# A change to a kernel

A Trainium2 kernel in raw Bass. Each change is traced through the code before it is run; then its result is given, and at the end why.

## The inputs

From the reference program:

~~~python
kernel_name = 'mk_seq_postln_d1_jaxref_r8_88e634'
~~~

The reference program's inputs, by name, type and shape:

~~~text
L0_attn_hidden_states: float32 [4, 512, 256]
L0_attn_Wq: float32 [256, 256]
L0_attn_Wk: float32 [256, 256]
L0_attn_Wv: float32 [256, 256]
L0_attn_Wb: float32 [256, 8]
L0_attn_conv_q: float32 [256, 4]
L0_attn_conv_k: float32 [256, 4]
L0_attn_conv_v: float32 [256, 4]
L0_attn_norm_w: float32 [32]
L0_attn_Wo: float32 [256, 256]
L0_ffn_Wr: float32 [256, 8]
L0_ffn_Wg: float32 [8, 256, 176]
L0_ffn_Wu: float32 [8, 256, 176]
L0_ffn_Wd: float32 [8, 176, 256]
~~~

## The kernel

This version passes the check below. Parts that the changes do not touch are left out, as marked.

~~~python
from contextlib import ExitStack
import concourse.bass as bass
from concourse import mybir
F32 = mybir.dt.float32
F32R = mybir.dt.float32r
F16 = mybir.dt.float16
I32 = mybir.dt.int32
ALU = mybir.AluOpType
ACT = mybir.ActivationFunctionType
AX = mybir.AxisListType
P = 128
B, T, D = 4, 512, 256
H, DH, TAPS = 8, 32, 4
HG, HL = 2, 4
C = 32
NC = T // C
G = HG * NC
KT = D // P
TT = T // P
E, I, TOP = 8, 176, 2
F = E * I
FT = F // P
# ... lines 23 to 28 left out
STEPS = TT * E + 5
# ... lines 30 to 32 left out
def blocks(ap):
    return ap.rearrange("p (g i) -> p g i", i=C)
def along(ap, n):
    return ap.unsqueeze(2).broadcast_to((ap.shape[0], ap.shape[1], n))
def build(nc, x, wq, wk, wv, wb, cq, ck, cv, norm_w, wo, wr, wg, wu, wd, out):
# ... lines 38 to 43 left out
    with ctx:
# ... lines 45 to 55 left out
        before = sb("before", [P, E, E])
        xT_hi, xT_lo = (sb(f"xT_{s}", [P, KT, T], F32R) for s in ("hi", "lo"))
        y = sb("y", [P, 3, HG * T])
        tok = sb("tok", [P, 3, G * C])
        big = sb("big", [P, 2 * G * C])
        bd1, bd2 = (sb(f"bd{j}", [P, 2, G, HL, C], F16) for j in (1, 2))
        halves = [sb(f"halves{j}", [P, 2, G * C], F16) for j in range(2)]
        R_h = sb("R_h", [P, 2, G, 2 * C], F16)
        zb = sb("zb", [P, G * C])
        R = sb("R", [P, G, 2 * C])
        A = sb("A", [P, C * C])
        X = sb("X", [P, C * C])
        beta, nbeta, th = sb("beta", [P, G]), sb("nbeta", [P, G]), sb("th", [P, G])
        ss, rs, rt = (sb(n, [P, 3 * G + HG]) for n in ("ss", "rs", "rt"))
        ri = sb("ri", [P, 3 * G + HG], I32)
        v_sum, v_beta, o_eps = sb("v_sum", [P, HG]), sb("v_beta", [P, G]), sb("o_eps", [P, HG])
# ... lines 72 to 85 left out
        v_scale = rs[:, 2 * G:2 * G + HG]
        so, ro, to, io = (a[:, 2 * G + HG:] for a in (ss, rs, rt, ri))
        kn, TTr, Mx, QeT = (tok[:, 0, :] for _ in range(4))
        qn, Qe = (tok[:, 1, :] for _ in range(2))
        knf, pt = (tok[:, 2, :] for _ in range(2))
# ... lines 91 to 100 left out
        Nst, PU = (big[:, j * G * C:(j + 1) * G * C].rearrange("p (g n) -> p g n", n=C) for j in range(2))
        on, sqo = big[:, 0:G * C], big[:, G * C:2 * G * C]
        x1 = xres
        WU_h = R[:].rearrange("p g n -> p (g n)").bitcast(F16).rearrange("p (s g n) -> p s g n", s=2, n=2 * C)
# ... lines 105 to 122 left out
        def loaded(j):
            return 16 * sum(2 if i < E else 1 for i in range(j % 2, j + 1, 2))
        BETWEEN = [range(0, 2), range(2, 6), range(6, 10), range(10, 14)]
        def earlier(b, k):
            return not isinstance(b, int) or b >= k
        TRANSPOSE_AT = {4: (0, 0), 7: (0, 1), 1: (1, 2)}
        EARLY = 2
        DOWN_AT = {6: (0, 0), 1: (1, 1), 3: (1, 2)}
        def due(table, n):
            t, e = divmod(n, E)
            if e in table and 0 <= t - table[e][0] < TT:
                return t - table[e][0], table[e][1]
            return None
        pa = ctx.enter_context(nc.psum_tensor("pa", [P, 4, BANK], F32))
        pg = [ctx.enter_context(nc.psum_tensor(f"pg{i}", [P, BANK], F32)) for i in range(2)]
        ph = ctx.enter_context(nc.psum_tensor("ph", [P, BANK], F32))
        py = ctx.enter_context(nc.psum_tensor("py", [P, BANK], F32))
        px = [ph, py]
        paf = pa[:].rearrange("p r n -> p (r n)")
        pa64 = paf.rearrange("p (g n) -> p g n", n=2 * C)
# ... lines 143 to 149 stand in the diff
            bdP_done inv_done mul_done TT_done bdT_done mm2_done wu_done mm4_done m_done n_done
            mm3_done qe_done pu_done mt_done bdM_done qet_done bdQe_done s_done rec_done o_ready
            otok_done sqo_done ro_done on_done of_done of_hi_done of_lo_done wo_ready x1_done pm_done down_done x2_done
            x2T_ready x2T_hi_done x2T_lo_done lg_ready lm_done exp_done cw_done
            gu_ready silu2_done h_done hT_ready hT_hi_done hT_lo_done y1_done out_ok
            setup roots_done quarter_done y_top_done pool_y_done pool_x_done dve_0 dve_p dve_a pool_a stats_done""".split()
        s = {n: sem(n) for n in names}
        PROJECT_AT = {1: 0, 2: 1, 3: 2, 4: 3, 5: 4, 6: 5, 8: 6}
        BETA_AT = 2
# ... lines 159 to 164 stand in the diff
        pool_prod = y[:, 1:3, :].rearrange("p j n -> p (j n)")
        x_top_prod = halves[0][:].rearrange("p s n -> p (s n)").bitcast(F32)
        S, Q = C // 2, C // 4
        def Y3(k, size):
            return Y[:, k * size * size:(k + 1) * size * size].rearrange("p (i j) -> p i j", j=size)
        def cube(buffer, at, rows, columns, depth):
            return buffer[:, at:at + rows * columns * depth].rearrange("p (i c j) -> p i c j", c=columns, j=depth)
        def multiply(eng, out4, left, right):
            k4 = out4.shape
            return eng.tensor_tensor(out4, left.unsqueeze(2).broadcast_to(k4), right.rearrange("p j c -> p c j").unsqueeze(1).broadcast_to(k4), ALU.mult)
        def y_cubes(buffer):
            return cube(buffer, 0, Q, Q, S), cube(buffer, Q * Q * S, Q, Q, Q)
        def y_products(eng, buffer, r0):
            left, right = y_cubes(buffer)
            rows = slice(S + r0, S + r0 + Q)
            return (multiply(eng, left, A3[:, rows, 0:S], X3[:, 0:S, 0:Q]),
                    multiply(eng, right, A3[:, rows, Q:S], X3[:, Q:S, Q:S]))
        def bank_of(n):
            return 1 + (n + 2) % 3
        def steps(step, first, last):
            if step:
                for n in range(first, last):
                    step(n)
# ... lines 188 to 190 left out
        def _(sp):
            def load_x(b):
                if b is not FIRST:
                    sp.wait_ge(s["rs_done"], b)
                sp.dma_start(xin[:], x[bass.ds(b, 1), :, :].rearrange("o (t p) n -> p (o t) n", p=P)).then_inc(s["ld_x"], 16)
            def load_res(b):
                if b is not LAST:
                    sp.wait_ge(s["sq_done"], 3 * (b + 2))
# ... lines 199 to 205 left out
            stage = big[:, 0:3 * KT * D].rearrange("p (t w n) -> p t w n", t=KT, w=3)
            for j, w in enumerate((wk, wq, wv)):
                sp.dma_start(stage[:, :, j, :], w.rearrange("(t p) n -> p t n", p=P)).then_inc(s["ld_w"], 16)
# ... lines 209 to 211 left out
            for q in range(HL):
# ... lines 213 to 216 left out
            for j, (hi, lo, src, n) in enumerate(PIECES):
                if j >= 2:
                    sp.wait_ge(s["stage_free"], j - 1)
                if j < E:
                    for half, w in enumerate(src):
                        sp.dma_start(slot(j)[:, :, half * I:(half + 1) * I], w.rearrange("(t p) n -> p t n", p=P)).then_inc(s[f"ld_slot{j % 2}"], 16)
                else:
                    sp.dma_start(slot(j), src.rearrange("(t p) n -> p t n", p=P)).then_inc(s[f"ld_slot{j % 2}"], 16)
                if j == 1:
                    load_x(1)
            load_res(0)
            load_x(2)
            with sp.Fori(1, B - 2) as b:
                load_res(b)
                load_x(b + 2)
                store(b - 1)
            for b in range(B - 2, B):
                load_res(b)
# ... lines 235 to 249 stand in the diff
                pe.matmul(dst, a_hi, b_hi, start=first, stop=False)
                pe.matmul(dst, a_hi, b_lo, start=False, stop=False)
                return pe.matmul(dst, a_lo, b_hi, start=False, stop=last)
            def three16(dst, bd, g, high, low):
                b_hi, b_lo = (bd[:, part, g, :, :].rearrange("p h i -> p (h i)") for part in range(2))
                pe.matmul(dst, b_hi, high, start=True, stop=False)
                pe.matmul(dst, b_hi, low, start=False, stop=False)
                return pe.matmul(dst, b_lo, high, start=False, stop=True)
            def x_transposes(b):
                pe.wait_ge(s["ld_x"], 16 * (b + 1))
                for k in range(KT):
                    for t in range(TT):
                        last = pe.transpose(pa[:, 1 + k, t * P:(t + 1) * P], xin[:, t, k * P:(k + 1) * P], ident[:])
                    last.then_inc(s["xT_ready"], 1)
            def projection(b, n):
                if n == 0:
# ... lines 266 to 268 left out
                for k in range(KT):
# ... lines 270 to 274 left out
                    last = three(pa[:, bank_of(n), :], a, c, xT_hi[:, k, :], xT_lo[:, k, :], k == 0, k == KT - 1)
                last.then_inc(s["proj_ready"], 1)
            def gram(b):
                if b is FIRST:
# ... lines 279 to 282 left out
                pe.wait_ge(s["bdK_done"], b + 1)
                pe.wait_ge(s["bdK_low"], b + 1)
                for g in range(G):
                    last = three16(pa64[:, g, :], bd1, g, rhs_h[0][:, g, :], rhs_h[1][:, g, :])
                last.then_inc(s["mm1_done"], 1)
            def solve(b, step, prepares):
                pe.wait_ge(s["R_lo"], b + 1)
                pe.wait_ge(s["A_done"], b + 1)
                pe.wait_ge(s["pt_done"], b + 1)
                pe.wait_ge(s["bdT_done"], b + 1)
                pe.wait_ge(s["bdT_low"], b + 1)
                for r in range(4):
                    for g in range(8 * r, 8 * r + 8):
                        last = three16(pa64[:, g, :], bd1, g, R_h[:, 0, g, :], R_h[:, 1, g, :])
                    last.then_inc(s["mm2_done"], 1)
                pe.wait_ge(s["bdKt_done"], b + 1)
                pe.wait_ge(s["bdKt_low"], b + 1)
                for r in range(4):
                    pe.wait_ge(s["wl_done"], 4 * b + r + 1)
                    for g in range(8 * r, 8 * r + 8):
                        last = three16(pa64[:, g, :], bd2, g, WU_h[:, 0, g, :], WU_h[:, 1, g, :])
                    last.then_inc(s["mm4_done"], 1)
                pe.wait_ge(s["bdP_done"], b + 1)
                pe.wait_ge(s["bdP_low"], b + 1)
                for r in range(4):
                    pe.wait_ge(s["m_done"], 4 * b + r + 1)
                    pe.wait_ge(s["n_done"], 4 * b + r + 1)
                    for g in range(8 * r, 8 * r + 8):
                        last = three16(pa64[:, g, :], bd2, g, WU_h[:, 0, g, :], WU_h[:, 1, g, :])
                    last.then_inc(s["mm3_done"], 1)
                steps(step, 20, 22)
# ... lines 314 to 317 left out
            def recurrence(b, step, prepares):
                pe.wait_ge(s["bdM_done"], b + 1)
                pe.wait_ge(s["bdM_low"], b + 1)
                for c in range(1, NC - 1):
                    pe.wait_ge(s["s_done"], (NC - 1) * b + c)
                    for hg in range(HG):
                        at = (c % 2) * HG * C + hg * C
                        last = three16(pa[:, 0, at:at + C], bd1, hg * NC + c, S_h[:, 0, hg, c, :], S_h[:, 1, hg, c, :])
                    last.then_inc(s["rec_done"], 1)
# ... lines 327 to 330 left out
            def outputs(b, prepares):
# ... lines 332 to 336 left out
                for hg in range(HG):
                    for c in range(NC):
                        last = three16(pa[:, 2 + hg, c * C:(c + 1) * C], bd2, hg * NC + c, S_h[:, 0, hg, c, :], S_h[:, 1, hg, c, :])
                    last.then_inc(s["o_ready"], 1)
            def out_projection(b):
                pe.wait_ge(s["otok_done"], HG * (b + 1))
                pe.wait_ge(s["of_lo_done"], b + 1)
                for t in range(TT):
                    for hg in range(HG):
                        at = hg * T + t * P
                        last = three(pa[:, t, 0:D], of_hi[:, at:at + P], of_lo[:, at:at + P], wo_hi[:, hg, :], wo_lo[:, hg, :], hg == 0, hg == HG - 1)
                    last.then_inc(s["wo_ready"], 1)
            def x2_transposes(b):
                pe.wait_ge(s["x2_done"], b + 1)
                for k in range(KT):
                    for t in range(TT):
                        last = pe.transpose(px[k][:, t * P:(t + 1) * P], x2[:, t, k * P:(k + 1) * P], ident[:])
                    last.then_inc(s["x2T_ready"], 1)
            def router(b):
                pe.wait_ge(s["x2T_lo_done"], KT * (b + 1))
                for t in range(TT):
                    for k in range(KT):
                        a, c = (w[:, k, t * P:(t + 1) * P] for w in (x2T_hi, x2T_lo))
                        last = three(ph[:, t * E:(t + 1) * E], a, c, wr_hi[:, k, :], wr_lo[:, k, :], k == 0, k == KT - 1)
                last.then_inc(s["lg_ready"], 1)
            def transposes(m, t, j):
# ... lines 363 to 366 left out
                for f in range(f0, f1):
                    last = pe.transpose(ph[:, (f - f0) * P:(f - f0 + 1) * P], h[:, f * P:(f + 1) * P], ident[:])
                last.then_inc(s["hT_ready"], 1)
            def down(m, t, j):
# ... lines 371 to 375 left out
                for f in range(f0, f1):
                    last = three(py[:, 0:D], hT_hi[:, at, f - f0, :], hT_lo[:, at, f - f0, :], wd_hi[:, f, :], wd_lo[:, f, :], f == 0, f == FT - 1)
                last.then_inc(s["down_done"], 1)
            def experts(m, n):
                t, e = divmod(n, E)
                if t < TT:
                    if n >= 2:
                        pe.wait_ge(s["h_done"], TT * E * m + n - 1)
                    for k in range(KT):
                        a, c = (w[:, k, t * P:(t + 1) * P] for w in (x2T_hi, x2T_lo))
                        last = three(pg[e % 2][:, 0:2 * I], a, c, gu_hi[:, k, e, :], gu_lo[:, k, e, :], k == 0, k == KT - 1)
                    last.then_inc(s["gu_ready"], 1)
# ... lines 388 to 391 left out
            def body(b, prepares, step):
                steps(step, EARLY, 20)
# ... lines 394 to 396 left out
                steps(step, TAIL, STEPS)
# ... lines 398 to 400 left out
                    gram(b + 1)
                router(b)
                if b is FIRST:
                    pe.wait_ge(s["split_ok"], 2)
                steps(lambda n: experts(b, n), 0, EARLY)
            pe.wait_ge(s["const_ok"], 1)
            pe.wait_ge(s["split_ok"], 1)
            x_transposes(0)
            for n in range(7):
                projection(0, n)
            gram(0)
            body(0, True, None)
            with pe.Fori(1, B - 1) as b:
                body(b, True, lambda n: experts(b - 1, n))
            body(B - 1, False, lambda n: experts(B - 2, n))
            for n in range(EARLY, STEPS):
# ... lines 417 to 427 stand in the diff
            def x_split(b):
                for k in range(KT):
                    act.wait_ge(s["xT_ready"], KT * b + k + 1)
                    act.activation(xT_hi[:, k, :], pa[:, 1 + k, :], ACT.Copy).then_inc(s["xT_hi_done"], 1)
            def taps_and_silu(b):
                act.wait_ge(s["proj_free"], 7 * b + 1)
                act.activation(blocks_of_beta(th), btr.rearrange("p (c r) -> p r c", r=C)[:, 0:HG, :], ACT.Tanh, scale=0.5).then_inc(s["th_done"], 1)
                for j in range(3):
                    for hg in range(HG):
                        n = HG * j + hg
                        act.wait_ge(s["proj_ready"], 7 * b + n + 2)
                        act.activation(y[:, j, hg * T:(hg + 1) * T], pa[:, bank_of(n + 1), :], ACT.Copy,
                                       scale=taps[:, j, hg, TAPS - 1:TAPS]).then_inc(s["tap_done"], 1)
                    if j:
                        silu(b, j - 1)
            def square(b, j):
                act.wait_ge(s["tok_done"], 3 * b + j + 1)
                if j < 2:
                    act.activation(sq[:, j * 1024:(j + 1) * 1024], tok[:, j, :], ACT.Square).then_inc(s["sq_done"], 1)
                else:
                    for hg in range(HG):
                        v = y[:, 2, hg * T:(hg + 1) * T]
                        last = act.activation(v, v, ACT.Square, accum_out=v_sum[:, hg:hg + 1])
                    last.then_inc(s["sq_done"], 1)
            def silu(b, j):
                act.wait_ge(s["proj_free"], 7 * b + 1 + HG * (j + 1))
                act.activation(y[:, j, :], y[:, j, :], ACT.Silu).then_inc(s["silu_done"], 1)
            def spread_k(b):
                act.wait_ge(s["knf_done"], b + 1)
                high(b, knf, 0, s["K_hi"])
                act.wait_ge(s["rhs1_done"], 2 * (b + 1))
                act.activation(rhs_h[0], rhs1, ACT.Copy).then_inc(s["rhs_hi"], 1)
# ... lines 460 to 467 stand in the diff
                act.activation(blocks(pt), pa64[:, :, C:2 * C], ACT.Copy).then_inc(s["pt_done"], 1)
            def high_p(b):
                act.wait_ge(s["bdKt_low"], b + 1)
                act.wait_ge(s["pm_done"], b + 1)
                high(b, pt, 1, s["P_hi"])
            def take_solved(b, step, prepares):
                act.wait_ge(s["TT_done"], b + 1)
                high(b, TTr, 0, s["T_hi"])
                spread(bd1, halves[0], s["bdT_done"], SHARE)
                steps(step, 18, 20)
                for r in range(4):
                    act.wait_ge(s["mm2_done"], 4 * b + r + 1)
                    act.activation(WU_h[:, 0, 8 * r:8 * r + 8, :], pa64[:, 8 * r:8 * r + 8, :], ACT.Copy).then_inc(s["wu_done"], 1)
                for r in range(4):
                    act.wait_ge(s["m_done"], 4 * b + r + 1)
                    act.activation(Nst[:, 8 * r:8 * r + 8, :], pa64[:, 8 * r:8 * r + 8, C:2 * C], ACT.Copy).then_inc(s["n_done"], 1)
                act.wait_ge(s["mm4_done"], 4 * (b + 1))
                spread(bd2, halves[1], s["bdP_done"], SHARE)
                act.wait_ge(s["mt_done"], b + 1)
                high(b, Mt, 0, s["M_hi"])
                spread(bd1, halves[0], s["bdM_done"])
# ... lines 489 to 491 left out
                steps(step, 20, 22)
# ... lines 493 to 496 left out
                spread(bd2, halves[1], s["bdQe_done"])
# ... lines 498 to 503 left out
            def x2_split(b):
                if b is not FIRST:
# ... lines 506 to 516 left out
                        act.wait_ge(s["h_done"], TT * E * m + n - 1)
                    act.wait_ge(s["gu_ready"], TT * E * m + n + 1)
                    act.activation(sg[:, e % 2, :], pg[e % 2][:, 0:I], ACT.Silu).then_inc(s["silu2_done"], 1)
                if due(TRANSPOSE_AT, n):
                    t, j = due(TRANSPOSE_AT, n)
                    f0, f1 = HT_CHUNKS[j]
                    k = NHT * t + j
                    if k >= 2:
                        act.wait_ge(s["down_done"], NHT * TT * m + k - 1)
                    act.wait_ge(s["hT_ready"], NHT * TT * m + k + 1)
                    act.activation(hT_hi[:, k % 2, 0:f1 - f0, :], ph[:, 0:(f1 - f0) * P].rearrange("p (f n) -> p f n", n=P), ACT.Copy).then_inc(s["hT_hi_done"], 1)
            def blocks_of_beta(ap):
                return ap[:].rearrange("p (r c) -> p r c", r=HG)
            act.wait_ge(s["zero_ok"], 1)
            def high_parts(part):
                for j in BETWEEN[part]:
# ... lines 533 to 539 stand in the diff
                    high_parts(1)
                    high_parts(2)
                take_solved(b, step, prepares)
                if prepares:
                    taps_and_silu(b + 1)
                steps(step, 22, 26)
                if prepares:
                    silu(b + 1, 2)
                steps(step, 26, 27)
                if prepares:
                    square(b + 1, 0)
                steps(step, 27, 28)
                if prepares:
                    square(b + 1, 1)
                steps(step, 28, TAIL + 1)
                if prepares:
                    square(b + 1, 2)
                steps(step, TAIL + 1, TAIL + 2)
                normalise_o(b)
                steps(step, TAIL + 2, 33)
                take_of(b)
                if step is None:
                    high_parts(3)
                steps(step, 33, STEPS)
                if prepares:
                    spread_k(b + 1)
                    high_k_tokens(b + 1)
                x2_split(b)
# ... lines 568 to 576 stand in the diff
            for j in range(3):
# ... lines 578 to 585 stand in the diff
                body(b, True, lambda n: experts(b - 1, n))
            body(B - 1, False, lambda n: experts(B - 2, n))
            for n in range(EARLY, STEPS):
                experts(B - 1, n)
        @block.gpsimd
        def _(pool):
            def low(b, src, k, before, done):
                pool.wait_ge(before, b + 1)
                pool.tensor_tensor(halves[k][:, 1, :], src, halves[k][:, 0, :], ALU.subtract).then_inc(done, 1)
            def low_starts(b):
                low(b, knf, 0, s["K_hi"], s["K_lo"])
                pool.wait_ge(s["rhs_hi"], b + 1)
                pool.tensor_tensor(rhs_h[1], rhs1, rhs_h[0], ALU.subtract).then_inc(s["rhs_lo"], 1)
                low(b, kn, 1, s["Kt_hi"], s["Kt_lo"])
                pool.wait_ge(s["R_hi"], b + 1)
                pool.tensor_tensor(R_h[:, 1, :, :], R[:], R_h[:, 0, :, :], ALU.subtract).then_inc(s["R_lo"], 1)
            def mask_p(b):
                pool.wait_ge(s["pt_done"], b + 1)
                pool.tensor_tensor(blocks(pt), blocks(pt), causal[:].unsqueeze(1).broadcast_to((P, G, C)), ALU.mult).then_inc(s["pm_done"], 1)
                low(b, pt, 1, s["P_hi"], s["P_lo"])
            def invert(b):
# ... lines 607 to 609 left out
                x_low = cube(prod, 0, Q, S, S)
                multiply(pool, x_low[:, :, :, 0:Q], X3[:, S + Q:C, S:S + Q], Y3(0, S)[:, 0:Q, :]).then_inc(s["pool_x_done"], 1)
# ... lines 612 to 614 left out
            def normalise_o(b):
                pool.wait_ge(s["roots_done"], b + 2)
                pool.tensor_tensor(blocks(on), blocks(otok), along(ro, C), ALU.mult).then_inc(s["on_done"], 1)
# ... lines 618 to 629 left out
            for q in range(HL):
                rows = slice(q * C, q * C + C)
                settled(pool.affine_select(out=causal[rows], in_=causal[rows], compare_op=ALU.is_ge, fill=0.0, base=0, pattern=[[1, C]], channel_multiplier=-1))
            settled(pool.memset(before[:], 1.0))
            pool.affine_select(out=before[:], in_=before[:], compare_op=ALU.is_gt, fill=0.0, base=0, pattern=[[1, E], [-1, E]], channel_multiplier=0).then_inc(s["const_ok"], 1)
            for bd in (bd1, bd2):
                pool.memset(bd[:].rearrange("p s g h i -> p (s g h i)").bitcast(F32), 0.0)
            settled(pool.memset(X[:], 0.0))
            pool.memset(X[:, ::C + 1], 1.0).then_inc(s["zero_ok"], 1)
            def low_parts(part):
                for j in BETWEEN[part]:
                    pool.wait_ge(s["mul_done"], j + 1)
                    pool.tensor_tensor(PIECES[j][1], slot(j), wide(PIECES[j][0]), ALU.subtract).then_inc(s["stage_free"], 1)
            def body(b, prepares, first=False):
                mask_p(b)
                if first:
                    low_parts(1)
                invert(b)
                if first:
# ... lines 649 to 659 stand in the diff
                    low_starts(b + 1)
            low_starts(0)
            low_parts(0)
            body(0, True, True)
            with pool.Fori(1, B - 1) as b:
                body(b, True)
            body(B - 1, False)
        @block.vector
        def _(dve):
            class Own:
                def __init__(self, semaphore, per_batch):
                    self.sem, self.per, self.n, self.b = semaphore, per_batch, 0, 0
                def begin(self, b, n=0):
                    self.b, self.n = b, n
                def __call__(self, ins):
                    self.n += 1
                    ins.then_inc(self.sem, 1)
                    return self.n
                def wait(self, k=None):
                    dve.wait_ge(self.sem, self.per * self.b + (self.n if k is None else k))
            own_p, own = Own(s["dve_p"], DVE_PREPARE), Own(s["dve_a"], DVE_MIX)
            def rsqrt(o, a, i, t, r, done=None):
# ... lines 682 to 685 left out
                o(dve.tensor_scalar(i, i, -1.0, MAGIC, ALU.mult, ALU.add))
                o.wait()
                o(dve.scalar_tensor_tensor(t, y, -0.5, y, ALU.mult, ALU.mult))
                o.wait()
                o(dve.tensor_tensor(t, t, a, ALU.mult))
                o.wait()
                o(dve.scalar_tensor_tensor(y, t, 1.5, y, ALU.add, ALU.mult))
                o.wait()
                o(dve.scalar_tensor_tensor(t, y, root, y, ALU.mult, ALU.mult))
                o.wait()
                o(dve.tensor_tensor(t, t, a, ALU.mult))
                o.wait()
                o(dve.scalar_tensor_tensor(t, t, -1.25 / root, t, ALU.add, ALU.mult))
                o.wait()
                ins = dve.scalar_tensor_tensor(r, t, 15.0 / 8.0, y, ALU.add, ALU.mult)
                if done:
                    ins.then_inc(done, 1)
# ... lines 703 to 705 left out
            def normalisers(o, rows):
# ... lines 707 to 711 left out
                o(dve.tensor_scalar(v, v, 1.0 / D, LN_EPS, ALU.mult, ALU.add))
                o(dve.scalar_tensor_tensor(m[:, :, 1], m[:, :, 1], 0.25, m[:, :, 1], ALU.mult, ALU.mult))
                o(dve.tensor_scalar(m[:, :, 0], m[:, :, 0], 0.5, None, ALU.mult))
# ... lines 715 to 718 left out
            def write_output(m):
                for t in range(TT):
                    ins = dve.tensor_scalar(yout[:, t, :], y1[:, t, :], mv[:, t, 0:1], ln_r[:, t:t + 1], ALU.subtract, ALU.mult)
                ins.then_inc(s["out_ok"], 1)
            def spread_low(b, dst, k, before, done):
                dve.wait_ge(before, b + 1)
                spread_blocks(dst, k, 1, 0, done)
            def spread_blocks(dst, k, part, first, done=None):
                for q in range(first, HL):
                    rows = slice(q * C, q * C + C)
                    last = dve.tensor_copy(dst[rows, part, :, q, :], blocks(halves[k][rows, part, :]))
                if done:
                    last.then_inc(done, 1)
# ... lines 732 to 739 left out
            def convolve(b, part):
# ... lines 741 to 747 left out
                ins = dve.scalar_tensor_tensor(at, pa[:, bank_of(n + 1), 0:T - shift], taps[:, j, hg, TAPS - 1 - shift:TAPS - shift], at, ALU.mult, ALU.add)
# ... lines 749 to 752 left out
                if n == 2 * HG - 1 and shift == TAPS - 1:
                    dve.wait_ge(s["th_done"], b + 1)
                    own_p(dve.tensor_scalar(beta[:], th[:], 0.5, 0.5, ALU.mult, ALU.add))
                    own_p(dve.tensor_scalar(nbeta[:], th[:], -0.5, -0.5, ALU.mult, ALU.add))
            def sum_squares(o, b):
                for j in range(2):
                    dve.wait_ge(s["sq_done"], 3 * b + j + 1)
                    o(dve.tensor_reduce(ss[:, j * G:(j + 1) * G], blocks(sq[:, j * 1024:(j + 1) * 1024]), AX.X, ALU.add))
                dve.wait_ge(s["sq_done"], 3 * b + 3)
                pairs = v_sum[:].unsqueeze(1).broadcast_to((P, C // HG, HG))
                o(dve.transpose(v_row[:], pairs))
                o.wait()
                o(dve.tensor_reduce(v_all[:], v_row[:], AX.X, ALU.add))
                o.wait()
                o(dve.transpose(v_row[:], v_all[:].broadcast_to((P, C))))
                o(dve.tensor_scalar(ss[:, 0:2 * G], ss[:, 0:2 * G], L2_EPS, None, ALU.add))
                o.wait()
                o(dve.tensor_scalar(ss[:, 2 * G:2 * G + HG], v_row[:, 0:HG], 1.0 / (T * DH), V_FLOOR, ALU.mult, ALU.add))
            def scales(b):
                dve.wait_ge(s["roots_done"], b + 1)
                dve.tensor_tensor(v_beta[:].rearrange("p (r c) -> p r c", r=HG), beta[:].rearrange("p (r c) -> p r c", r=HG), along(v_scale, NC), ALU.mult)
                dve.tensor_scalar(rs[:, G:2 * G], rs[:, G:2 * G], float(DH) ** -0.5, None, ALU.mult).then_inc(s["rs_done"], 1)
# ... lines 775 to 787 stand in the diff
                dve.transpose(A[:].rearrange("p (i j) -> p i j", j=C), pa64[:, :, 0:C].rearrange("p g i -> p i g")).then_inc(s["A_done"], 1)
            def invert(b, step):
                own.begin(b)
                dve.wait_ge(s["A_done"], b + 1)
                own(dve.tensor_copy(X[:, C::2 * C + 2], A[:, C::2 * C + 2]))
                size = 2
# ... lines 794 to 800 stand in the diff
                            products = cube(prod, k * size ** 3, size, size, size)
                            if half == 0:
# ... lines 803 to 809 stand in the diff
                            o3 = Y3(k, size) if half == 0 else X3[:, mid:end, lo:mid]
                            ins = dve.tensor_reduce(o3, cube(prod, k * size ** 3, size, size, size), AX.X, ALU.add)
                            if (2 * size, half, k) == (S, 1, pairs - 1):
                                ins.then_inc(s["quarter_done"], 1)
                            else:
                                own(ins)
                    size *= 2
                YS = Y3(0, S)
                def sum_y(buffer, r0):
# ... lines 819 to 850 stand in the diff
            def take_m(b, step):
                dve.wait_ge(s["T_hi"], b + 1)
                dve.tensor_tensor(halves[0][:, 1, :], TTr, halves[0][:, 0, :], ALU.subtract).then_inc(s["T_lo"], 1)
                spread_blocks(bd1, 0, 0, SHARE)
                spread_low(b, bd1, 0, s["T_lo"], s["bdT_low"])
                steps(step, 18, 20)
                for r in range(4):
                    dve.wait_ge(s["wu_done"], 4 * b + r + 1)
                    gs = slice(8 * r, 8 * r + 8)
                    dve.tensor_tensor(WU_h[:, 1, gs, :], pa64[:, gs, :], WU_h[:, 0, gs, :], ALU.subtract).then_inc(s["wl_done"], 1)
                for r in range(4):
                    dve.wait_ge(s["mm4_done"], 4 * b + r + 1)
                    gs = slice(8 * r, 8 * r + 8)
                    dve.tensor_tensor(blocks(Mx)[:, gs, :], pa64[:, gs, 0:C], eye[:].unsqueeze(1).broadcast_to((P, 8, C)), ALU.add).then_inc(s["m_done"], 1)
                spread_blocks(bd2, 1, 0, SHARE)
                spread_low(b, bd2, 1, s["P_lo"], s["bdP_low"])
                dve.wait_ge(s["m_done"], 4 * (b + 1))
                dve.transpose(Mt, Mx).then_inc(s["mt_done"], 1)
            def recurrence(b, step, prepares):
                for r in range(4):
                    dve.wait_ge(s["mm3_done"], 4 * b + r + 1)
                    gs = slice(8 * r, 8 * r + 8)
                    dve.tensor_tensor(blocks(Qe)[:, gs, :], pa64[:, gs, 0:C], blocks(qn)[:, gs, :], ALU.add).then_inc(s["qe_done"], 1)
# ... lines 874 to 876 left out
                steps(step, 20, 22)
# ... lines 878 to 883 left out
                for c in range(NC - 1):
# ... lines 885 to 895 left out
                    if c == 1:
                        spread_low(b, bd2, 1, s["Q_lo"], s["bdQe_low"])
# ... lines 898 to 907 left out
            def take_output(b):
                for hg in range(HG):
# ... lines 910 to 912 left out
                    dve.tensor_tensor(blocks(otok)[:, gs, :], pa[:, 2 + hg, :].rearrange("p (c n) -> p c n", n=C), PU[:, gs, :], ALU.add).then_inc(s["otok_done"], 1)
            def roots(b):
                own(dve.scalar_tensor_tensor(o_eps[:], v_scale, RMS_EPS, v_scale, ALU.mult, ALU.mult))
                dve.wait_ge(s["sqo_done"], b + 1)
                own(dve.tensor_reduce(so, blocks(sqo), AX.X, ALU.add))
                own.wait()
                so3 = so.rearrange("p (r c) -> p r c", r=HG)
                own(dve.scalar_tensor_tensor(so3, so3, 1.0 / DH, along(o_eps[:], NC), ALU.mult, ALU.add))
                own.wait()
                rsqrt(own, ss[:], ri[:], rt[:], rs[:], s["roots_done"])
# ... lines 923 to 934 left out
            def layer_norm(b, with_output):
# ... lines 936 to 946 left out
                for t in range(TT):
                    ins = dve.tensor_scalar(x2[:, t, :], x1[:, t, :], mv[:, TT + t, 0:1], ln_r[:, TT + t:TT + t + 1], ALU.subtract, ALU.mult)
# ... lines 949 to 953 left out
            def shift_logits(b):
                if b is not FIRST:
# ... lines 956 to 962 left out
            def route(b):
# ... lines 964 to 969 left out
                own(dve.tensor_tensor(pr[:], pr[:], row[:, 2, :].unsqueeze(2).broadcast_to(k3), ALU.mult))
# ... lines 971 to 975 left out
                own(dve.tensor_tensor(tie, tie, before[:].unsqueeze(1).broadcast_to(k4), ALU.mult))
# ... lines 977 to 981 left out
                own(dve.scalar_tensor_tensor(rank[:], rank[:], TOP - 0.5, pr[:], ALU.is_lt, ALU.mult))
# ... lines 983 to 987 left out
                dve.tensor_tensor(cw[:], rank[:], row[:, 2, :].unsqueeze(2).broadcast_to(k3), ALU.mult).then_inc(s["cw_done"], 1)
                assert b is LAST or own.n == DVE_MIX, own.n
            def experts(m, n):
# ... lines 991 to 993 left out
                if t < TT:
# ... lines 995 to 997 left out
                    dve.scalar_tensor_tensor(h[:, e * I:(e + 1) * I], pg[e % 2][:, I:2 * I], cw[:, t, e:e + 1], sg[:, e % 2, :], ALU.mult, ALU.mult).then_inc(s["h_done"], 1)
# ... lines 999 to 1014 left out
            dve.wait_ge(s["ld_small"], 16 * 9)
            dve.wait_ge(s["ld_w"], 16 * 4)
            for k in range(KT):
                dve.tensor_copy(wb_wide[:, k, :].rearrange("p (l r) -> p r l", r=C)[:, 0:HG, :], wb_raw[:, k, :].rearrange("p (r l) -> p r l", l=HL))
            stage = big[:, 0:3 * KT * D].rearrange("p (t w n) -> p t w n", t=KT, w=3)
            stage_o = big[:, 1536:1536 + HG * D].rearrange("p (g n) -> p g n", g=HG)
            dve.tensor_copy(w_hi[:], stage)
            dve.tensor_copy(wr_hi[:], wr_raw[:])
            dve.tensor_scalar(stage_o, stage_o, norm_col[:], None, ALU.mult).then_inc(k0, 1)
            dve.wait_ge(k0, 1)
            dve.tensor_copy(wo_hi[:], stage_o)
            dve.tensor_copy(wb_hi[:], wb_wide[:]).then_inc(k0, 1)
            dve.wait_ge(k0, 2)
            dve.tensor_tensor(w_lo[:], stage, wide(w_hi[:]), ALU.subtract)
            dve.tensor_tensor(wr_lo[:], wr_raw[:], wide(wr_hi[:]), ALU.subtract)
            dve.tensor_tensor(wo_lo[:], stage_o, wide(wo_hi[:]), ALU.subtract)
# ... lines 1031 to 1047 stand in the diff
                    to_tokens(b + 1, 2)
                steps(step, TAIL, TAIL + 1)
                take_output(b)
                steps(step, TAIL + 1, TAIL + 2)
                if prepares:
                    sum_squares(own, b + 1)
                roots(b)
                if prepares:
# ... lines 1056 to 1062 stand in the diff
                if prepares:
                    to_channels(b + 1)
                layer_norm(b, step is not None)
                if prepares:
                    spread_low(b + 1, bd1, 0, s["K_lo"], s["bdK_low"])
                x2_low(b)
                if prepares:
                    take_a(b + 1)
                shift_logits(b)
                if prepares:
                    spread_low(b + 1, bd2, 1, s["Kt_lo"], s["bdKt_low"])
                route(b)
                if step is None:
                    dve.wait_ge(s["stage_free"], len(PIECES))
                    dve.tensor_copy(v_all[:], ss[:, 0:1]).then_inc(s["split_ok"], 1)
                steps(lambda n: experts(b, n), 0, EARLY)
            own_0 = Own(s["dve_0"], 0)
            dve.memset(ss[:], 1.0).then_inc(k0, 1)
            dve.wait_ge(k0, 3)
            x_split(0)
            take_beta(0)
            for part in range(3 * HG * (TAPS - 1)):
                convolve(0, part)
            for j in range(3):
                to_tokens(0, j)
            sum_squares(own_0, 0)
# ... lines 1089 to 1096 stand in the diff
            spread_low(0, bd1, 0, s["K_lo"], s["bdK_low"])
            spread_low(0, bd2, 1, s["Kt_lo"], s["bdKt_low"])
            take_a(0)
            body(0, True, None)
            with dve.Fori(1, B - 1) as b:
                body(b, True, lambda n: experts(b - 1, n))
            body(B - 1, False, lambda n: experts(B - 2, n))
            for n in range(EARLY, STEPS):
                experts(B - 1, n)
            dve.wait_ge(s["stats_done"], TT * B)
            normalisers(own_0, slice(0, TT))
            dve.wait_ge(s["cw_done"], B)
            write_output(B - 1)
NAMES = ["hidden_states", "Wq", "Wk", "Wv", "Wb", "conv_q", "conv_k", "conv_v", "norm_w", "Wo"]
_INS = [f"L0_attn_{n}" for n in NAMES] + [f"L0_ffn_{n}" for n in ("Wr", "Wg", "Wu", "Wd")]
def kernel(**inputs):
# ... lines 1113 to 1124 left out
~~~

## The check

Each version is built for the chip and then run in the instruction-level simulator with its race detector on. The run must end, and the outputs must be finite and agree with the reference within bounds. A version can fail by a data race, a semaphore race, a deadlock, NaN or inf, wrong values, a read of memory that it has not written, or a refusal by the build. The simulator fills memory that was never written with NaN and refuses most reads of bytes that still belong to an earlier tile.

## Change 1, to the kernel above

~~~diff
--- before.py
+++ after.py
@@ -143,7 +143,7 @@
         names = """ld_x ld_res ld_small ld_w ld_slot0 ld_slot1 st_out
             const_ok split_ok stage_free zero_ok
             xT_ready xT_hi_done xT_lo_done proj_ready tap_done proj_free th_done silu_done tok_done
-            sq_done rs_done norm_done bdKt_done knf_done rhs1_done bdK_done mm1_done pt_done A_done
+            sq_done rs_done kn_done Rk_done Rv_done qn_done bdKt_done knf_done rhs1_done bdK_done mm1_done pt_done A_done
             rhs_hi rhs_lo R_hi R_lo wl_done
             K_hi K_lo bdK_low Kt_hi Kt_lo bdKt_low T_hi T_lo bdT_low P_hi P_lo bdP_low
             M_hi M_lo bdM_low Q_hi Q_lo bdQe_low
@@ -159,6 +159,7 @@
         CONVOLVE_AT = {3 + n: (2 * n, 2 * n + 1) for n in range(9)}
         EXPERT_AT = {c: 22 + c - 8 for c in range(8, NC - 1)}
         SHARE = 2
+        AT_STAGE = [1, 0, 0, 0,  0, 1, 0, 1,  1, 1, 1, 1,  1, 1, 2, 1, 1, 2, 1]
         TO_TOKENS_AT = {12: 0, 13: 1}
         TAIL = 29
         A3, X3 = (m[:].rearrange("p (i j) -> p i j", j=C) for m in (A, X))
@@ -235,15 +236,11 @@
                 store(b - 1)
             store(B - 1)
             sp.wait_ge(s["st_out"], 16 * B)
-        def scale_v(eng, b):
+        def normalise_k(eng, b):
             eng.wait_ge(s["rs_done"], b + 1)
-            eng.tensor_tensor(R[:, :, C:2 * C], blocks(tok[:, 2, :]), along(v_beta[:], C), ALU.mult).then_inc(s["norm_done"], 1)
-        def normalise(eng, b):
-            k_rs, q_rs = rs[:, 0:G], rs[:, G:2 * G]
-            eng.tensor_tensor(blocks(kn), blocks(tok[:, 0, :]), along(k_rs, C), ALU.mult).then_inc(s["norm_done"], 1)
-            eng.wait_ge(s["norm_done"], 4 * b + 2)
-            eng.tensor_tensor(R[:, :, 0:C], blocks(kn), along(nbeta[:], C), ALU.mult).then_inc(s["norm_done"], 1)
-            eng.tensor_tensor(blocks(qn), blocks(tok[:, 1, :]), along(q_rs, C), ALU.mult).then_inc(s["norm_done"], 1)
+            eng.tensor_tensor(blocks(kn), blocks(tok[:, 0, :]), along(rs[:, 0:G], C), ALU.mult).then_inc(s["kn_done"], 1)
+            eng.wait_ge(s["kn_done"], b + 1)
+            eng.tensor_tensor(R[:, :, 0:C], blocks(kn), along(nbeta[:], C), ALU.mult).then_inc(s["Rk_done"], 1)
         @block.tensor
         def _(pe):
             def three(dst, a_hi, a_lo, b_hi, b_lo, first, last):
@@ -417,11 +414,12 @@
                 experts(B - 1, n)
         @block.scalar
         def _(act):
-            def spread(dst, src, done, n=HL):
-                for q in range(n):
+            def spread(dst, src, done, n=HL, first=0):
+                for q in range(first, n):
                     rows = slice(q * C, q * C + C)
                     last = act.activation(dst[rows, 0, :, q, :], blocks(src[rows, 0, :]), ACT.Copy)
-                last.then_inc(done, 1)
+                if done:
+                    last.then_inc(done, 1)
             def high(b, src, k, done):
                 act.activation(halves[k][:, 0, :], src, ACT.Copy).then_inc(done, 1)
                 act.wait_ge(done, b + 1)
@@ -460,8 +458,7 @@
                 spread(bd1, halves[0], s["bdK_done"])
             def high_k_tokens(b):
                 high(b, kn, 1, s["Kt_hi"])
-            def spread_k_tokens(b):
-                spread(bd2, halves[1], s["bdKt_done"])
+            def high_r(b):
                 act.activation(R_h[:, 0, :, :], R[:], ACT.Copy).then_inc(s["R_hi"], 1)
             def take_p(b):
                 act.wait_ge(s["A_done"], b + 1)
@@ -533,7 +530,10 @@
                     act.wait_ge(s[f"ld_slot{j % 2}"], loaded(j))
                     act.activation(PIECES[j][0], slot(j), ACT.Copy).then_inc(s["mul_done"], 1)
             def body(b, prepares, step):
-                steps(step, EARLY, 6)
+                spread(bd2, halves[1], None, HL // 2)
+                steps(step, EARLY, EARLY + 1)
+                spread(bd2, halves[1], s["bdKt_done"], HL, HL // 2)
+                steps(step, EARLY + 1, 6)
                 high_p(b)
                 steps(step, 6, 18)
                 if step is None:
@@ -568,9 +568,9 @@
                 if prepares:
                     take_p(b + 1)
                 exponential(b)
-                if prepares:
-                    spread_k_tokens(b + 1)
                 steps(lambda n: experts(b, n), 0, EARLY)
+                if prepares:
+                    high_r(b + 1)
             x_split(0)
             taps_and_silu(0)
             silu(0, 2)
@@ -578,8 +578,8 @@
                 square(0, j)
             spread_k(0)
             high_k_tokens(0)
-            spread_k_tokens(0)
             take_p(0)
+            high_r(0)
             high_parts(0)
             body(0, True, None)
             with act.Fori(1, B - 1) as b:
@@ -649,11 +649,9 @@
                     low_parts(2)
                 low_later(b)
                 normalise_o(b)
-                if prepares:
-                    scale_v(pool, b + 1)
                 low_of(b)
                 if prepares:
-                    normalise(pool, b + 1)
+                    normalise_k(pool, b + 1)
                 if first:
                     low_parts(3)
                 if prepares:
@@ -775,13 +773,19 @@
             def to_tokens(b, j):
                 dve.wait_ge(s["silu_done"], 3 * b + j + 1)
                 dve.transpose(tok[:, j, :], y[:, j, :]).then_inc(s["tok_done"], 1)
+            def normalise_v(b):
+                dve.wait_ge(s["rs_done"], b + 1)
+                dve.tensor_tensor(R[:, :, C:2 * C], blocks(tok[:, 2, :]), along(v_beta[:], C), ALU.mult).then_inc(s["Rv_done"], 1)
+            def normalise_q(b):
+                dve.tensor_tensor(blocks(qn), blocks(tok[:, 1, :]), along(rs[:, G:2 * G], C), ALU.mult).then_inc(s["qn_done"], 1)
             def k_to_channels(b):
-                dve.wait_ge(s["norm_done"], 4 * b + 2)
+                dve.wait_ge(s["Rv_done"], b + 1)
+                dve.wait_ge(s["kn_done"], b + 1)
                 dve.transpose(knf, kn).then_inc(s["knf_done"], 1)
             def to_channels(b):
-                dve.wait_ge(s["norm_done"], 4 * b + 3)
+                dve.wait_ge(s["Rk_done"], b + 1)
                 dve.transpose(rhs1[:, :, 0:C], R[:, :, 0:C]).then_inc(s["rhs1_done"], 1)
-                dve.wait_ge(s["norm_done"], 4 * (b + 1))
+                dve.wait_ge(s["qn_done"], b + 1)
                 dve.transpose(rhs1[:, :, C:2 * C], blocks(qn)).then_inc(s["rhs1_done"], 1)
             def take_a(b):
                 dve.wait_ge(s["mm1_done"], b + 1)
@@ -794,7 +798,7 @@
                 while size < S:
                     pairs = C // (2 * size)
                     for half in range(2):
-                        step(size)
+                        step()
                         own.wait()
                         for k in range(pairs):
                             lo, mid, end = 2 * k * size, (2 * k + 1) * size, (2 * k + 2) * size
@@ -803,7 +807,7 @@
                                 own(multiply(dve, products, A3[:, mid:end, lo:mid], X3[:, lo:mid, lo:mid]))
                             else:
                                 own(multiply(dve, products, X3[:, mid:end, mid:end], Y3(k, size)))
-                        step(size)
+                        step()
                         own.wait()
                         for k in range(pairs):
                             lo, mid, end = 2 * k * size, (2 * k + 1) * size, (2 * k + 2) * size
@@ -819,32 +823,32 @@
                     left, right = y_cubes(buffer)
                     own(dve.tensor_reduce(YS[:, r0:r0 + Q, 0:Q], left, AX.X, ALU.add))
                     return dve.tensor_reduce(YS[:, r0:r0 + Q, Q:S], right, AX.X, ALU.add)
-                step(S)
+                step()
                 own.wait()
                 dve.wait_ge(s["quarter_done"], b + 1)
                 for ins in y_products(dve, prod, 0):
                     own(ins)
-                step(S)
+                step()
                 own.wait()
                 sum_y(prod, 0).then_inc(s["y_top_done"], 1)
-                step(S)
+                step()
                 own.wait()
                 dve.wait_ge(s["y_top_done"], b + 1)
                 x_top = cube(x_top_prod, 0, Q, S, Q)
                 own(multiply(dve, x_top, X3[:, S:S + Q, S:S + Q], YS[:, 0:Q, :]))
-                step(S)
+                step()
                 dve.wait_ge(s["pool_y_done"], b + 1)
                 own(sum_y(pool_prod, Q))
-                step(S)
+                step()
                 own.wait()
                 own(dve.tensor_reduce(X3[:, S:S + Q, 0:S], x_top, AX.X, ALU.add))
                 x_low = cube(prod, 0, Q, S, S)
                 own(multiply(dve, x_low[:, :, :, Q:S], X3[:, S + Q:C, S + Q:C], YS[:, Q:S, :]))
-                step(S)
+                step()
                 own.wait()
                 dve.wait_ge(s["pool_x_done"], b + 1)
                 own(dve.tensor_reduce(X3[:, S + Q:C, 0:S], x_low, AX.X, ALU.add))
-                step(S)
+                step()
                 own.wait()
                 dve.wait_ge(s["R_lo"], b + 1)
                 dve.transpose(blocks(TTr).rearrange("p g i -> p i g"), X3[:]).then_inc(s["TT_done"], 1)
@@ -1031,17 +1035,12 @@
             dve.tensor_tensor(wb_lo[:], wb_wide[:], wide(wb_hi[:]), ALU.subtract).then_inc(s["split_ok"], 1)
             dve.wait_ge(s["split_ok"], 1)
             def body(b, prepares, step):
-                place = iter(range(EARLY, 18))
-                stage = iter(range(20))
-                def within_inversion(size):
-                    if size == 2 and next(stage) % 3:
-                        return
-                    n = next(place, None)
-                    if step and n is not None:
-                        step(n)
+                stage = iter(range(len(AT_STAGE)))
+                def within_inversion():
+                    k = next(stage)
+                    before = EARLY + sum(AT_STAGE[:k])
+                    steps(step, before, before + AT_STAGE[k])
                 invert(b, within_inversion)
-                for n in place:
-                    steps(step, n, n + 1)
                 take_m(b, step)
                 recurrence(b, step, prepares)
                 if prepares:
@@ -1056,7 +1055,12 @@
                     scales(b + 1)
                 steps(step, TAIL + 2, 33)
                 o_to_channels(b)
-                steps(step, 33, STEPS)
+                if prepares:
+                    normalise_v(b + 1)
+                steps(step, 33, 35)
+                if prepares:
+                    normalise_q(b + 1)
+                steps(step, 35, STEPS)
                 if prepares:
                     k_to_channels(b + 1)
                 add_x(b)
@@ -1089,8 +1093,9 @@
             own_0.wait()
             rsqrt(own_0, ss[:], ri[:], rt[:], rs[:], s["roots_done"])
             scales(0)
-            scale_v(dve, 0)
-            normalise(dve, 0)
+            normalise_k(dve, 0)
+            normalise_v(0)
+            normalise_q(0)
             k_to_channels(0)
             to_channels(0)
             dve.wait_ge(s["zero_ok"], 1)
~~~

### Trace

1. Hunks in order.
   - Names: `norm_done` becomes `kn_done`, `Rk_done`, `Rv_done`, `qn_done`.
   - `AT_STAGE`: a new 19-entry table.
   - `scale_v`/`normalise` become `normalise_k(eng, b)`, which writes kn (tok 0) and R[:, :, 0:C].
   - `spread` gains `first` and an optional `done`.
   - `spread_k_tokens` is split: `high_r` writes R_h part 0, and the bd2 spread moves to the head of ACT `body`, in two halves around step 2.
   - ACT tail and prologue: `high_r` follows the early experts, or follows `take_p(0)`.
   - Pool: `scale_v` goes and `normalise_k` stays.
   - DVE: new `normalise_v` (R[:, :, C:2C]) and `normalise_q` (tok 1), with changed waits in `k_to_channels` and `to_channels`.
   - `invert`: `step()` takes no argument, and `within_inversion` is table driven.
   - DVE body: new calls around steps 33 to 35. The prologue calls change too.

2. Names and counts. Every printed `norm_done` wait or increment is replaced: two in `to_channels`, one in `k_to_channels`, and the rest in the removed functions. The text gains three semaphores. Per batch each new semaphore rises once: kn by `normalise_k`, Rk by its second op, Rv and qn by DVE. The waits are all `b + 1`, so they match for b = 0, 1 and 3.

3. Could kn_done be met by different increments? DVE raises it to 1 in the prologue. Pool raises it for batch 1 only after `eng.wait_ge(s["rs_done"], 2)`, which DVE signals later on its own queue. Pool's next increment needs rs_done 3, reached by DVE only after its own `kn_done` wait at 2. One increment is outstanding at a time, so each wait has one meaning.

4. `AT_STAGE` arithmetic. `while size < S` with S = 16 runs sizes 2, 4 and 8, two halves each, two `step()` calls per half: 12. The tail has calls before the first products, before `sum_y(prod, 0)`, before x_top, before pool_y_done, after `sum_y(pool_prod, Q)`, before the last reduce, and before the TTr transpose: 7. The total is 19, equal to 4+4+4+7 entries, so `next(stage)` never runs out. The sums are 1, 2, 4 and 9, total 16. Call 0 runs range(2, 3), call 7 runs (2+2, 5) = n 4, and call 18 has before = 17 and runs n 17. Experts 2 to 17 each run once, and `take_m` continues with 18.

5. Can the new placement hang DVE against ACT? ACT `experts` n needs PE's gu_ready, and PE waits for `h_done` of n-2. ACT runs n = 2 to 5, then `high_p`, which waits for bdKt_low (DVE, previous body) and pm_done (Pool, after pt_done). Neither waits on this inversion. Pool's `quarter_done` and `y_top_done` waits are served by DVE after expert steps up to 10, and no ACT or PE step up to 10 waits on Pool's inversion in printed lines. No cycle closes. With `step` None, `steps` does nothing.

6. `normalise_v(b+1)` on DVE. It reads v_beta, written in `scales` without an increment; the following `rs` write carries rs_done on the same strict-FIFO engine. The Trainium skill's VectorE page warns that same-engine read-after-write needs a semaphore, and `dve.wait_ge(s["rs_done"], b + 1)` is that wait. tok 2 was written by `to_tokens(b+1, 2)` much earlier on the same queue. Its output shares bytes with WU_h, read by PE in mm3 of batch b; `recurrence` waits for `mm3_done` 4b+1 to 4b+4 on DVE first. ACT's WU_h writes precede mm4, and so precede mm3. The bytes are free.

7. Does the tok 2 reuse race? `k_to_channels` writes knf over tok 2 after `dve.wait_ge(s["Rv_done"], b + 1)`, so the read of v has finished. kn from Pool is covered by the kn_done wait.

8. `normalise_q` has no wait of its own. rs[:, G:2G] was completed under rs_done, awaited in `normalise_v`, which always precedes it (prologue and body). ACT's square of tok 1 ended before DVE's `sq_done` wait in `sum_squares`. It works in place, element on element, and the read in `to_channels` follows `qn_done`. Operands are fp32 SBUF tensors with 128 partitions, legal on VectorE.

9. Pool `normalise_k`. Its rs_done wait now stands after `low_of(b)`; that wait also orders R's first half behind mm3, because DVE passed mm3_done before `scales(b+1)`. ACT's square of tok 0 is ordered through sq_done and rs_done. Pool writes R columns 0 to 31 and DVE columns 32 to 63 of each group, which are disjoint. nbeta is rewritten by DVE next batch, after its `Rk_done` wait. kn is waited on before the second op, as Pool needs.

10. Is R complete when ACT runs `high_r(b+1)`? It has no wait, but `spread_k` passed `rhs1_done` 2(b+2). The first of those increments follows DVE's wait on Rk_done, and `knf_done` follows its wait on Rv_done. Both writers are therefore ordered before ACT. R_h part 0 was last read by mm2 of batch b, awaited by ACT in `take_solved`. Pool's R_h part 1 and its read of R follow R_hi, and PE and the DVE transpose over kn wait for R_lo.

11. Late `high_r`: does anything before it need R_lo? ACT `take_p` needs A_done, which needs mm1_done; `gram` needs K and rhs parts. DVE's `spread_low` on Kt needs Kt_lo, which Pool issues before its R_hi wait. Experts 0 and 1 need gu_ready, silu2 and cw, none tied to R_lo in printed lines. At b = 0, split_ok 2 needs stage_free; Pool's `low_parts(3)` stands before `low_starts(1)`, and ACT's `high_parts(3)` stands before too. In the prologue, `take_p(0)` likewise needs only Kt_lo at most. No hang follows.

12. bd2 spread at body head. `spread(bd2, halves[1], None, 2)` covers q 0 and 1; `spread(..., HL, HL // 2)` covers q 2 and 3 and raises bdKt_done once, and FIFO completion covers the first pair. halves[1] part 0 was awaited in `high`. Pool only reads it until `high_p`, the next writer, on ACT after both spreads. PE's old reads of bd2 (Qe outputs) ended before o_ready, reached by ACT through otok and sqo. PE mm4 waits bdKt_done, and DVE's later share in rows 2 and 3 waits mm4_done. The other callers keep `first=0` and a real `done`. The last batch also needs its spread, and body(3) runs it unconditionally.

13. Left-out lines hide where `otok`, the `of` source and the slots live. The old Pool code already wrote R beside DVE's transposes, and v and q tokens were live there, so the printed lines show no new overlap.

14. Weighing: no fault was found. The riskiest new access is ACT's unwaited read of R in `high_r`, closed by `act.wait_ge(s["rhs1_done"], 2 * (b + 1))` in `spread_k` together with DVE's Rv_done and Rk_done waits. The forecast is that the version passes.

Verdict before the run: it passes the check (chance of passing: 90 in 100).

### Result

The version failed with a data race.

~~~text
RaceCondition: Single-core race (core 0)
WRITE(halves1) without proper synchronization with prior op READ(halves1) which is Activation instruction #28, but this WRITE is only synchronized with Activation instructions through #27.
Prior Instruction I-3854 : ACT Activation out=[dt.float16@bd2_set:[[8192, 32], [128, 32], [1, 32]]] in=[dt.float16@halves1_set:[[2048, 32], [1, 1024]], 0, 1, 0] func=ActivationFunctionType.Copy 
Current Instruction I-3860 : ACT Activation wait:S[pm_done]>=1 out=[dt.float16@halves1_set:[[2048, 128], [1, 1024]]] in=[dt.float32@tok_set+2048:[[3072, 128], [1, 1024]], 0, 1, 0] func=ActivationFunctionType.Copy  update:S[P_hi]++1
~~~

## Trying a fix

The current instruction is `high_p`: it waits for `pm_done` at 1, writes `halves1` from `pt` and raises `P_hi`. The prior one, Activation #28, is the q = 0 copy of the bd2 spread at the head of ACT `body`. The old `spread_k_tokens` ran before `take_p`, so `pt_done` and Pool's `pm_done` also covered its reads. Change 1 moved the spread behind `take_p`; the two waits of `high_p`, `bdKt_low` and `pm_done`, no longer cover it, hence "through #27". Queue order alone does not close this write-after-read. A repair can be an ACT wait on `bdKt_done`, raised by the last of the four copies and hence covering the earlier ones. Placing it in `high_p` keeps the moved, halved spread. No other printed place shows the same slip.

~~~diff
--- before.py
+++ after.py
@@ -465,4 +465,5 @@
                 act.activation(blocks(pt), pa64[:, :, C:2 * C], ACT.Copy).then_inc(s["pt_done"], 1)
             def high_p(b):
+                act.wait_ge(s["bdKt_done"], b + 1)
                 act.wait_ge(s["bdKt_low"], b + 1)
                 act.wait_ge(s["pm_done"], b + 1)
~~~

`bdKt_done` rises once per batch, at the q = 3 copy, so `b + 1` is its count and all four reads precede the write. The increment stands earlier on the same queue and depends on nothing behind the wait, so no deadlock or ambiguous count arises. The remaining risk is a second fault hidden by the early stop, most likely in the later `high_r` or where `prod` and other left-out buffers overlap; printed orderings there look closed. Chance of passing: 87 in 100.

The patched version passed the check.

The pass confirms that `high_p` lacked an ordering behind the bd2 spread, and that no second fault in the check lay behind it; the patched version was not run on a chip. The wait cures the fault and keeps the halved spread. "The old `spread_k_tokens` ran before `take_p`" holds for the prologue alone: in `body` it followed `take_p(b + 1)`, and `R_hi` carried its reads.

## Why change 1 failed

A ScalarE write over bytes that an earlier ScalarE instruction read needs a wait reaching that read's completion or an explicit drain; queue order does not count. The rule comes from the check's message. Before the change, the spread preceded the R_h copy that raises `R_hi`, and Pool awaits `R_hi` in `low_starts` before `mask_p`, so `pm_done` carried the reads in every batch. In the prologue `pt_done` did so too.

The Trainium skill's PSUM page calls ScalarE's queue strict FIFO, and its VectorE page reports measured stale values for a same-engine read after a write. This case is a write after a read on one engine, and no chip run is shown here, so harm on a chip is unsettled.

The trace in hindsight. Step 12 went wrong: "Pool only reads it until `high_p`, the next writer, on ACT after both spreads." It took issue order on ACT as protection, though step 6 had demanded a wait for a same-engine pair on DVE. It checked `bdKt_done` only for PE and never asked which wait in `high_p` reaches the reads.

In Pool's prologue `low_starts(0)` and `low_parts(0)` precede `mask_p`, and their waits on `R_hi` and `mul_done` are met by ACT instructions issued before the body. Steps 10 and 11 followed the moved `high_r` for its own data and for hangs, but not for the ordering its old place after the spread gave to others. Step 14 then named ACT's read of R in `high_r` as the riskiest access, when the uncovered one was the write in `high_p`.

In later bodies experts 2 to 5 stand between. The chain through `gu_ready` and `h_done` likely covers the spreads there, but the DVE wait is left out; the patched version does not depend on it. The counts in steps 2 and 4 hold on recount.

To carry over. When reads of a buffer move past the instruction whose semaphore used to carry their completion (here the `R_hi` copy), trace every wait before the next write back to its source and ask whether that source now precedes the reads. Do this even for a writer on the same ScalarE queue, and separately for the first body, where no expert steps intervene.
